# A change to a kernel

A Trainium2 kernel in raw Bass. Each change is traced through the code before it is run; then its result is given, and at the end why.

## The inputs

From the reference program:

~~~python
kernel_name = 'mk_rec_standalone_d1_rec_r8_f56a24'
_drawn_inputs = setup_inputs
def setup_inputs(seed: int=0):
    np.random.seed(seed)
    _w = jnp.asarray
    def _rec_inputs():
        import jax
        import jax.numpy as jnp
        _rk = jax.random.key(seed)
        r_users = jax.random.randint(jax.random.fold_in(_rk, 1), (1024,), 19, 49991, jnp.int32)
        return r_users
    r_users = _rec_inputs()
    def _L0_rec_setup():
        import jax, jax.numpy as jnp
        import numpy as np
        NUM_USERS = 6250
        NUM_ITEMS = 12500
        N_NODES = NUM_USERS + NUM_ITEMS
        NNZ = 250000
        LATENT = 64
        MINI = 16
        N_LAYERS = 3
        BATCH = 1024
        def _propagate(all_emb, rows, cols, vals):
            acc = all_emb
            x = all_emb
            for _ in range(N_LAYERS):
                x = jax.ops.segment_sum(vals[:, None] * x[cols], rows, num_segments=N_NODES)
                acc = acc + x
            return acc / (N_LAYERS + 1)
        def _upsample_nearest(x):
            idx = jnp.arange(LATENT) * MINI // LATENT
            return x[:, idx]
        key = jax.random.key(seed)
        ks = jax.random.split(key, 10)
        return {'emb_user': 0.1 * jax.random.normal(ks[0], (NUM_USERS, LATENT), jnp.float32), 'emb_item': 0.1 * jax.random.normal(ks[1], (NUM_ITEMS, LATENT), jnp.float32), 'bias_user': jnp.zeros((NUM_USERS, 1), jnp.float32), 'bias_item': jnp.zeros((NUM_ITEMS, 1), jnp.float32), 'mm_emb_user': 0.1 * jax.random.normal(ks[2], (NUM_USERS, MINI), jnp.float32), 'mm_emb_item': 0.1 * jax.random.normal(ks[3], (NUM_ITEMS, MINI), jnp.float32), 'graph_vals': jax.random.uniform(ks[4], (NNZ,), jnp.float32) / 32.0, 'users': jax.random.randint(ks[5], (BATCH,), 0, NUM_USERS, jnp.int32), 'graph_rows': jax.random.randint(ks[6], (NNZ,), 0, N_NODES, jnp.int32), 'graph_cols': jax.random.randint(ks[7], (NNZ,), 0, N_NODES, jnp.int32)}
    _L0_rec_all = _L0_rec_setup()
    _L0_rec_in = {k: v for k, v in _L0_rec_all.items() if k in ('emb_user', 'emb_item', 'bias_user', 'bias_item', 'mm_emb_user', 'mm_emb_item', 'graph_vals', 'graph_rows', 'graph_cols')}
    del _L0_rec_all
    return {'r_users': r_users, 'L0_rec_emb_user': _L0_rec_in['emb_user'], 'L0_rec_emb_item': _L0_rec_in['emb_item'], 'L0_rec_bias_user': _L0_rec_in['bias_user'], 'L0_rec_bias_item': _L0_rec_in['bias_item'], 'L0_rec_mm_emb_user': _L0_rec_in['mm_emb_user'], 'L0_rec_mm_emb_item': _L0_rec_in['mm_emb_item'], 'L0_rec_graph_vals': _L0_rec_in['graph_vals'], 'L0_rec_graph_rows': _L0_rec_in['graph_rows'], 'L0_rec_graph_cols': _L0_rec_in['graph_cols']}
def setup_inputs(seed=0):
    import zlib
    import numpy as np
    out = dict(_drawn_inputs(seed))
    spreads = {'L0_rec_bias_user': (0.0, 0.44), 'L0_rec_bias_item': (0.0, 0.1)}
    factors = {'L0_rec_emb_user': 8.0,
     'L0_rec_emb_item': 8.0,
     'L0_rec_mm_emb_user': 8.0,
     'L0_rec_mm_emb_item': 8.0,
     'L0_rec_graph_vals': 8.0}
    for name, (base, spread) in spreads.items():
        noise = np.random.default_rng([zlib.crc32(name.encode()), seed]).standard_normal(out[name].shape)
        drawn = base * np.exp(spread * noise) if base else spread * noise
        out[name] = jnp.asarray(drawn.astype(out[name].dtype))
    for name, factor in factors.items():
        out[name] = (out[name] * factor).astype(out[name].dtype)
    return out
~~~

## The kernel

This version passes the check below. Parts that the changes do not touch are left out, as marked.

~~~python
import itertools
from contextlib import ExitStack
import concourse.bass as bass
from concourse import mybir
FP32 = mybir.dt.float32
BF16 = mybir.dt.bfloat16
I32 = mybir.dt.int32
U16 = mybir.dt.uint16
U8 = mybir.dt.uint8
ALU = mybir.AluOpType
ACT = mybir.ActivationFunctionType
AX = mybir.AxisListType
P = 128
USERS, ITEMS, F, MINI = 6250, 12500, 64, 16
NODES = USERS + ITEMS
NNZ = 250000
BATCH = 1024
LAYERS = 3
TILES = -(-NODES // P)
LOG_N = 18
WIDE = (1 << LOG_N) // P
LOG_WIDE = LOG_N - 7
T = 1960
LAST_E = NNZ - (P - 1) * T
FILL_ROW = 255 * P
LIFT = 24
SENTINEL = -float(1 << 100)
SUPERS = -(-TILES // 2)
BLOCK = 4
CHUNK = P * BLOCK
RUNS = TILES + 2
PAD = BLOCK - 1
PER_SUPER = PAD * (RUNS - 1) + CHUNK - 1
REAL = -(-(NNZ + SUPERS * PER_SUPER) // CHUNK)
DUMMIES = REAL * CHUNK - NNZ
EXTRA = DUMMIES - SUPERS * PER_SUPER
NEVER = 1.0e6
HALF = 64
ROWS_M = 3 * HALF
MWIDE = 16 * ROWS_M
CHUNKS_M = 4 * ROWS_M
SKIP = CHUNKS_M - REAL
CH0 = SKIP // 8 * 8
CHUNKS = CHUNKS_M - CH0
BODIES = CHUNKS // 8
P0 = CH0 // 4
B_FIRST = (2 * HALF * 1024 - DUMMIES) // WIDE
B_EDGE = 2 * HALF * 1024 - DUMMIES - B_FIRST * WIDE
B_LEN = (HALF - B_FIRST) * WIDE
assert CH0 % 4 == 0 and BODIES * 8 == CHUNKS and 0 < B_EDGE < WIDE
PIECE_P = [(P0, HALF, HALF + P0), (HALF, 2 * HALF, 0), (2 * HALF, ROWS_M, 2 * HALF)]
UB = 64
MOST_BLOCKS = (NNZ + SUPERS * (PAD * TILES + PAD)) // BLOCK
UNITS = -(-(MOST_BLOCKS + TILES * UB) // UB)
IU = 8
ITERS = -(-UNITS // IU)
ITERS += ITERS % 2
UNITS = ITERS * IU
UCOLS = -(-UNITS // P)
POSTS = UNITS * UB
ROW = BLOCK * F + BLOCK // 2
HROW = ROW // 2
assert POSTS % P == 0 and (POSTS // P) % 4 == 0
HG = 14
PAIRS = HG // 2
HIST = T // HG
assert HIST * HG == T and HIST % 2 == 0
VALUES = TILES + 1
PASSES = [(k, [j for j in range(k - 1, -1, -1) if j >= 9] if k > LOG_WIDE else [],
           [j for j in range(k - 1, -1, -1) if j < 9 or k <= LOG_WIDE]) for k in range(1, LOG_N + 1)]
WITHIN = {7: 0, 8: 1, 2: 2, 3: 3, 4: 4, 5: 5, 6: 6, 0: 7, 1: 8, 9: 9, 10: 10}
UTILES = -(-USERS // P)
U_LANES = USERS - (UTILES - 1) * P
I_FIRST = UTILES * P - USERS
I_TILES = (NODES // P) - UTILES
I_LAST = NODES - (NODES // P) * P
PIECES = [(UTILES, UTILES + 12), (UTILES + 12, TILES), (0, UTILES)]
TOT_DONE = len(PIECES)
SPLIT = 21
SPLITS = TILES // SPLIT
assert SPLITS * SPLIT == TILES
PARTS = 3
XT = PARTS * F
NB = 500
MT = BATCH // P
def build(nc, users, emb_u, emb_i, bias_u, bias_i, mm_u, mm_i, vals, rows, cols, out):
    lanes_d = nc.dram_tensor("lanes_d", [1, CHUNKS_M * CHUNK], BF16)
    dummies_d = nc.dram_tensor("dummies_d", [1, B_LEN], I32)
    runs_d = nc.dram_tensor("runs_d", [1, CHUNKS_M * P], BF16)
    posts = nc.dram_tensor("posts", [POSTS + CHUNKS * P, ROW], FP32)
    bias_parts = nc.dram_tensor("bias_parts", [3, ITEMS], BF16)
    unit_map = nc.dram_tensor("unit_map", [P, UCOLS], I32)
    user_rows = nc.dram_tensor("user_rows", [P * UTILES, F], FP32)
    out_v = out.rearrange("(p m) n -> p m n", m=MT)
    posts_flat = posts.rearrange("r w -> (r w)")
    with ExitStack() as ctx:
        def sb(name, shape, dt):
            return ctx.enter_context(nc.sbuf_tensor(name, shape, dt))
        def sem(name):
            return ctx.enter_context(nc.semaphore(name))
# ... lines 101 to 127 left out
        def table(a, n, rows_=SUPERS):
            return total[0:rows_, a:a + n]
        W = RUNS + 1
# ... lines 131 to 203 left out
        zeros = sb("zeros", [P, RUNS], FP32)
        nothing = sb("nothing", [P, 512], BF16)
        wide_lane = sb("wide_lane", [P, P, 8], BF16)
        turn_i = sb("turn_i", [P, 8], I32)
# ... lines 208 to 223 left out
        psum = ctx.enter_context(nc.psum_tensor("psum", [P, 8, 512], FP32))
# ... lines 225 to 261 left out
        s_ahead = sem("s_ahead")
        s_lturn = sem("s_lturn")
        s_turned = sem("s_turned")
        s_novals = sem("s_novals")
        s_lanes = sem("s_lanes")
        s_lanesd = sem("s_lanesd")
        s_decoded = sem("s_decoded")
        s_uword = sem("s_uword")
        s_umap = sem("s_umap")
        s_uoff = sem("s_uoff")
        s_x1 = sem("s_x1")
        s_xr = sem("s_xr")
        s_x2 = sem("s_x2")
        s_x3 = sem("s_x3")
        s_taken = sem("s_taken")
        s_clean = sem("s_clean")
        s_idx = [sem(f"s_idx{h}") for h in range(2)]
        s_drow = [sem(f"s_drow{h}") for h in range(2)]
        s_rhot = sem("s_rhot")
        s_found = sem("s_found")
        s_placing = sem("s_placing")
        s_orders = sem("s_orders")
        s_pace = sem("s_pace")
        s_sppace = sem("s_sppace")
        s_ringed = sem("s_ringed")
        s_hots = sem("s_hots")
        s_sent = sem("s_sent")
        s_msg = sem("s_msg")
        s_scat = [sem(f"s_scat{h}") for h in range(2)]
        s_got = [sem(f"s_got{s}") for s in range(2)]
        s_spread = sem("s_spread")
        s_laned = sem("s_laned")
        s_copied = sem("s_copied")
        s_digits = sem("s_digits")
        s_power = sem("s_power")
        s_lows = sem("s_lows")
        s_unit = sem("s_unit")
        s_slots = sem("s_slots")
        s_add = sem("s_add")
        s_tot = sem("s_tot")
        s_who = sem("s_who")
        s_whoidx = sem("s_whoidx")
        s_whobias = sem("s_whobias")
        s_urows = sem("s_urows")
        s_uemb = sem("s_uemb")
        s_ut = sem("s_ut")
        s_stage = sem("s_stage")
        s_it = sem("s_it")
        s_bias = sem("s_bias")
        s_biasp = sem("s_biasp")
        s_biasd = sem("s_biasd")
        s_biast = sem("s_biast")
        s_part1 = sem("s_part1")
        s_rest1 = sem("s_rest1")
        s_part2 = sem("s_part2")
        s_part3 = sem("s_part3")
        s_placed = sem("s_placed")
        s_ustage = sem("s_ustage")
        s_u = sem("s_u")
        s_rate = sem("s_rate")
        s_sig = sem("s_sig")
        s_out = [sem(f"s_out{m}") for m in range(MT)]
        batches = [[(0, UTILES + 4 * n, 4)] for n in range(I_TILES // 4)] + [[(0, UTILES - 1, 1), (1, TILES - 2, 2)]]
        columns = [[(0, I_FIRST + 4 * P * n, 4 * P)] for n in range(I_TILES // 4)] + \
            [[(U_LANES, 0, I_FIRST), (P, ITEMS - I_LAST - P, P + I_LAST)]]
        def piece_of(n):
            return max(k + 1 for k, (a, b) in enumerate(PIECES) for _, t, m in batches[n] if t < b and a < t + m)
        def width(n):
            return sum(k for _, _, k in batches[n]) * P
        def pair(of, bit, way):
            at = WITHIN[bit] if way == 1 or bit < LOG_WIDE else bit - LOG_WIDE
            v = of[:, 0:WIDE].rearrange("p (a w c) -> p a w c", w=2, c=1 << at)
            return [v[:, :, 0, :]], [v[:, :, 1, :]]
        def merged(of, bit, way):
            if way == 2 and bit == 10:
                cuts = ((0, WIDE, WIDE // 2), (WIDE, MWIDE, HALF))
            elif way == 2:
                cuts = ((0, MWIDE, 512 if bit == 9 else 1 << (bit - LOG_WIDE)),)
            else:
                cuts = ((0, MWIDE, 1 << WITHIN[bit]),)
            views = [of[:, a:b].rearrange("p (a w c) -> p a w c", w=2, c=c) for a, b, c in cuts]
            return [v[:, :, 0, :] for v in views], [v[:, :, 1, :] for v in views]
        def group(of, g):
            if g == 2:
                return [of[:, WIDE:MWIDE].rearrange("p (k o s) -> p o k s", o=2, s=HALF)]
            return [of[:, 0:WIDE].rearrange("p (o k s) -> p o k s", o=2, s=P)[:, :, :, g * HALF:(g + 1) * HALF]]
        def by_row(of, p):
            if p == 2 * HALF:
                return of[:, WIDE:MWIDE].rearrange("p (k o s) -> p s o k", o=2, s=HALF)
            s, n = (HALF + P0, HALF - P0) if p == P0 else (0, HALF)
            return of[:, 0:WIDE].rearrange("p (o k s) -> p s o k", o=2, s=P)[:, s:s + n, :, :]
        MSTEPS_HIGH = [16, 15, 14, 13, 12, 11, 10, 9]
        MSTEPS_LOW = [8, 7, 6, 5, 4, 3, 2, 1, 0]
        TURNS = 2 * (LOG_N - LOG_WIDE)
        SORT_STEPS = sum(len(a) + len(b) for _, a, b in PASSES)
        STRETCHES = [(sum(len(b) for k, a, b in PASSES if not a), True)]
        for k, second_way, first_way in PASSES:
            if second_way:
                STRETCHES += [(len(second_way), True), (len(first_way), k < LOG_N)]
        assert sum(n for n, _ in STRETCHES) == SORT_STEPS
        KEY_SORTED = SORT_STEPS + 4 * TURNS
        KEY_M1 = KEY_SORTED + 6
        KEY_HIGH = KEY_M1 + 2 + len(MSTEPS_HIGH)
        KEY_M2 = KEY_HIGH + 6
        KEY_LOW = KEY_M2 + len(MSTEPS_LOW)
        KEY_M3 = KEY_LOW + 6
        LOAD_HIGH = SORT_STEPS + 2 + len(MSTEPS_HIGH)
        LOAD_LOW = LOAD_HIGH + len(MSTEPS_LOW)
# ... lines 370 to 375 left out
        AT_SORTED = (SORT_STEPS + TURNS) % 2
        AT_M1 = 1 - AT_SORTED
        AT_HIGH = (AT_M1 + 1 + len(MSTEPS_HIGH)) % 2
        AT_M2 = 1 - AT_HIGH
        AT_LOW = (AT_M2 + len(MSTEPS_LOW)) % 2
        AT_M3 = 1 - AT_LOW
        AHEADS = SORT_STEPS + 1 + len(MSTEPS_HIGH) + len(MSTEPS_LOW)
        block = ctx.enter_context(nc.Block())
        @block.sync
        def _(sp):
# ... lines 386 to 430 left out
            sp.wait_ge(s_decoded, 1)
            for layer in range(LAYERS):
                done = layer * CHUNKS
                sp.wait_ge(s_x3, (layer + 1) * SPLITS)
                with sp.Fori(0, BODIES) as i:
                    for h in range(2):
                        sp.wait_ge(s_hots, i * 8 + (done + h * 4 + 4))
                        sp.sem_inc(s_sppace, 1)
                        sp.dma_start(idx[h], lanes_d[0:1, bass.ds(i * (8 * CHUNK) + (CH0 + h * 4) * CHUNK, 4 * CHUNK)].broadcast_to([P, 4 * CHUNK])).then_inc(s_idx[h], 16)
                        if layer == 0:
                            sp.wait_ge(s_rhot, i * 2 + (h + 1))
                            sp.sem_inc(s_sppace, 1)
                            sp.dma_start(runs_r[h], runs_d[0:1, bass.ds(i * (8 * P) + (CH0 + h * 4) * P, 4 * P)].broadcast_to([P, 4 * P])).then_inc(s_drow[h], 16)
                for h in range(2):
                    sp.wait_ge(s_scat[h], 64 * BODIES * (layer + 1))
                with sp.Fori(0, ITERS // 2) as i:
                    for s in range(2):
                        sp.wait_ge(s_digits, i * 2 + (layer * ITERS + s + 1))
                        sp.sem_inc(s_sppace, 1)
                        sp.dma_start(got[s], posts_flat[bass.ds(i * (2 * IU * UB * ROW) + s * IU * UB * ROW, IU * UB * ROW)].rearrange(
                            "(u p w) -> p u w", u=IU, w=HROW)).then_inc(s_got[s], 16)
# ... lines 452 to 462 left out
        def _(act):
# ... lines 464 to 469 left out
            def ahead():
                if steps:
                    act.wait_ge(s_load, steps)
                else:
                    act.wait_ge(s_vals, 32)
                    act.wait_ge(s_blank, 4)
                if turns:
                    act.wait_ge(s_lturn, 4 * turns)
                nc.scalar.activation(loads[1 - at][:, 0:WIDE], loads[at][:, 0:WIDE], ACT.Copy).then_inc(s_ahead, 1)
            def mask_of(n):
                act.wait_ge(s_greater, n + 1)
                if n >= 2:
                    act.wait_ge(s_load, n - 1)
                nc.scalar.activation(masks[n % 2].bitcast(FP32), greater[n % 2], ACT.Relu).then_inc(s_mask, 1)
            def bring():
                act.wait_ge(s_load, steps)
                for b in range(4):
                    act.wait_ge(s_turned, 8 * turns + 4 + b + 1)
                    nc.scalar.activation(loads[1 - at][:, b * 512:(b + 1) * 512], psum[:, 4 + b, :],
                                         ACT.Copy).then_inc(s_lturn, 1)
            for count, turn_after in STRETCHES:
                mask_of(steps)
# ... lines 492 to 500 left out
            for b in range(4):
                act.wait_ge(s_turned, TN_M1 + 6 + b + 1)
                nc.scalar.activation(loads[AT_M1][:, b * 512:(b + 1) * 512], psum[:, 6 + b % 2, :], ACT.Copy).then_inc(s_lturn, 1)
            def ahead_m(n, at):
                act.wait_ge(s_load, n)
                nc.scalar.activation(loads[1 - at], loads[at], ACT.Copy).then_inc(s_ahead, 1)
            act.wait_ge(s_novals, 1)
            act.wait_ge(s_lturn, LT_M1)
# ... lines 509 to 512 left out
            for b in range(6):
                act.wait_ge(s_turned, TN_M2 + 6 + b + 1)
                nc.scalar.activation(loads[AT_M2][:, b * 512:(b + 1) * 512], psum[:, 6 + b % 2, :], ACT.Copy).then_inc(s_lturn, 1)
            act.wait_ge(s_lturn, LT_M2)
            for n in range(len(MSTEPS_LOW)):
                ahead_m(LOAD_HIGH + n, (AT_M2 + n) % 2)
            act.wait_ge(s_load, LOAD_LOW)
            for b in range(6):
                act.wait_ge(s_turned, TN_M3 + 6 + b + 1)
                nc.scalar.activation(loads[AT_M3][:, b * 512:(b + 1) * 512], psum[:, 6 + b % 2, :], ACT.Copy).then_inc(s_lturn, 1)
            act.wait_ge(s_decoded, 1)
            act.wait_ge(s_x0, 1)
            act.wait_ge(s_zeroed, 64)
            def cast_one(layer, q):
                a, b = q * SPLIT, (q + 1) * SPLIT
                nc.scalar.activation(xparts[:, a:b, 0, :], new3[:, a:b, :], ACT.Copy).then_inc(s_x1, 1)
            def cast_two(layer, q):
                a, b = q * SPLIT, (q + 1) * SPLIT
                act.wait_ge(s_xr, layer * SPLITS + q + 1)
                nc.scalar.activation(xparts[:, a:b, 1, :], rest[q % 2], ACT.Copy).then_inc(s_x2, 1)
            for layer in range(LAYERS):
                done = layer * CHUNKS
                if layer:
                    act.wait_ge(s_add, layer * ITERS + 2)
                cast_one(layer, 0)
                for q in range(SPLITS):
                    if q + 1 < SPLITS:
                        cast_one(layer, q + 1)
                    cast_two(layer, q)
                with act.Fori(0, BODIES) as i:
                    for n in range(8):
                        h, c = n // 4, n % 4
                        if c == 0:
                            act.wait_ge(s_ringed, i * 2 + (layer * BODIES * 2 + h + 1))
                        act.wait_ge(s_sent, i * 8 + (done + n + 5))
                        for b in range(BLOCK):
                            of = msg[:, n, b // 2 * HROW + b % 2 * F:b // 2 * HROW + b % 2 * F + F]
                            last = nc.scalar.activation(of, psum[:, n, b * F:(b + 1) * F], ACT.Copy,
                                                        scale=vring[:, h, c * BLOCK + b:c * BLOCK + b + 1])
                        last.then_inc(s_msg, 1)
                with act.Fori(0, ITERS // 2) as i:
                    for s in range(2):
                        it = layer * ITERS + s
                        act.wait_ge(s_got[s], i * 16 + (layer * ITERS // 2 + 1) * 16)
                        act.wait_ge(s_unit, i * 2 + (it + 1))
                        nc.scalar.activation(lanes_c[s], lanes_t[s], ACT.Copy).then_inc(s_laned, 1)
                        nc.scalar.activation(high[s], got_high[s], ACT.Copy).then_inc(s_copied, 1)
                        for k, scale in enumerate((2.0 ** -15, 2.0 ** -23)):
                            last = nc.scalar.activation(digits[s][:, k, :].rearrange("p (u w) -> p u w", u=IU), got_byte[s][k],
                                                        ACT.Copy, scale=scale)
                        last.then_inc(s_digits, 1)
            def stage(n):
                act.wait_ge(s_tot, TOT_DONE - len(PIECES) + piece_of(n))
                if n >= 2:
                    act.wait_ge(s_it, n - 1)
                for q, t, k in batches[n]:
                    last = nc.scalar.activation(
                        istage[:, n % 2, q:q + k, :, :],
                        total[:, t * F:(t + k) * F].rearrange("p (t o f) -> p t o f", t=k, o=1).broadcast_to([P, k, 2, F]),
                        ACT.Copy, scale=1.0 / (LAYERS + 1))
                last.then_inc(s_stage, 1)
            def second(n):
                act.wait_ge(s_rest1, n + 1)
                w = width(n)
                if n >= 2:
                    act.wait_ge(s_placed, n - 1)
                nc.scalar.activation(part2[:, n % 2, 0:w], rest1[:, n % 2, 0:w], ACT.Copy).then_inc(s_part2, 1)
            stage(0)
            stage(1)
            for n in range(len(batches)):
                act.wait_ge(s_it, n + 1)
                for c, a, w in columns[n]:
                    last = nc.scalar.activation(items_12[:, a:a + w], psum[:, n % 2, c:c + w], ACT.Copy)
                last.then_inc(s_part1, 1)
                if n >= 1:
                    second(n - 1)
                if n + 2 < len(batches):
                    stage(n + 2)
            second(len(batches) - 1)
            act.wait_ge(s_uemb, 16 * MT)
            nc.scalar.activation(ustage, who_emb.rearrange("p m (o f) -> p m o f", o=1).broadcast_to([P, MT, 2, F]),
                                 ACT.Copy, scale=1.0 / (LAYERS + 1)).then_inc(s_ustage, 1)
            act.wait_ge(s_whobias, 16 * MT)
            act.sem_inc(s_sig, MT)
            def rate(j, first):
                for m in range(MT):
                    act.wait_ge(s_rate, j * MT + (m + 1))
                    if not first:
                        act.wait_ge(s_out[m], j * 16)
                    nc.scalar.activation(rated[:, m, :], psum[:, m, 0:NB], ACT.Sigmoid,
                                         bias=who_bias[:, m:m + 1]).then_inc(s_sig, 1)
            rate(0, True)
            with act.Fori(1, ITEMS // NB) as j:
                rate(j, False)
        @block.gpsimd
        def _(pool):
# ... lines 609 to 619 left out
            def greater_of(j, way):
                low, high = pair(keys[at], j, way)
                if steps:
                    pool.wait_ge(s_key, steps + 4 * turns)
                if steps >= 2:
                    pool.wait_ge(s_mask, steps - 1)
                nc.gpsimd.tensor_tensor(greater[steps % 2].rearrange("p (a c) -> p a c", c=low[0].shape[2]), low[0], high[0],
                                        ALU.subtract).then_inc(s_greater, 1)
# ... lines 628 to 641 left out
            pool.wait_ge(s_zeroed, 64)
            for layer in range(LAYERS):
                done = layer * CHUNKS
                pool.wait_ge(s_taken, (layer + 1) * SPLITS)
                pool.wait_ge(s_x3, (layer + 1) * SPLITS)
                pool.memset(new[:, :], 0.0).then_inc(s_clean, 1)
                with pool.Fori(0, BODIES) as i:
                    for n in range(8):
                        h, c = n // 4, n % 4
                        pool.wait_ge(s_msg, i * 8 + (done + n + 9))
                        pool.sem_inc(s_pace, 1)
                        pool.indirect_dma_start(
                            out=posts[:, :], out_offset=bass.IndirectOffsetOnAxis(ap=dring[:, h, c:c + 1], axis=0),
# ... lines 655 to 666 left out
        def _(dve):
            chain = [0]
            def link(ins):
                chain[0] += 1
                ins.then_inc(s_dve, 1)
                dve.wait_ge(s_dve, chain[0])
# ... lines 673 to 678 left out
            nc.vector.memset(zeros[:, :], 0.0)
            nc.vector.memset(nothing[:, :], 0.0)
            nc.vector.memset(xparts[:, TILES, :, :], 0.0)
            nc.vector.memset(edge_i, (SUPERS << 23) | ((RUNS - 1) << 15))
            link(nc.vector.memset(ones_f[:, :], 1.0))
            dve.wait_ge(s_const, 9)
            dve.sem_inc(s_blank, 1)
            nc.vector.tensor_copy(lane_f[:, 0:1], lane_i[:, :])
            nc.vector.tensor_copy(iota_r[:, :], iota_i[:, :])
# ... lines 688 to 714 left out
            def hot_group(i, s, first):
                if not first:
                    dve.wait_ge(s_hotused, i * 2 + (s - 1))
                of = [b[:, bass.ds(i * (2 * HG) + s * HG, HG)].rearrange("p (g o c) -> p g o c", o=1, c=2) for b in (col_b, row_b)]
                split = SUPERS * HG
                for x, a, n in ((0, 0, SUPERS), (1, split, VALUES)):
                    last = nc.vector.tensor_tensor(hots[s][:, a:a + n * HG].rearrange("p (g v c) -> p g v c", g=PAIRS, c=2),
                                                   of[x].broadcast_to([P, PAIRS, n, 2]),
                                                   value_no[:, 0:n, :].rearrange("p (o v) c -> p o v c", o=1).broadcast_to([P, PAIRS, n, 2]),
                                                   ALU.is_equal)
                last.then_inc(s_hot, 1)
            for s in range(2):
                hot_group(0, s, True)
            with dve.Fori(1, HIST // 2) as i:
                for s in range(2):
# ... lines 730 to 756 left out
            link(nc.vector.tensor_copy(each, each_i))
            dve.sem_inc(s_sums, 1)
            dve.wait_ge(s_above, 1)
            link(nc.vector.tensor_scalar(cum, cum, above, None, ALU.add))
# ... lines 761 to 789 left out
            link(nc.vector.scalar_tensor_tensor(delta[:, 1:TILES + 1], start[:, 1:TILES + 1], -1.0 / BLOCK, blocks[:, 0:TILES], ALU.mult, ALU.add))
            dve.sem_inc(s_delta, 1)
            link(nc.vector.memset(dflat, 0.0))
            dve.wait_ge(s_dturn, 1)
# ... lines 794 to 858 left out
            def short_runs(v):
                if len(v.shape) > 3 or v.shape[2] < 512:
                    return v
                if v.shape[1] > 1:
                    return v.rearrange("p a (x c) -> p x a c", c=256)
                return v.rearrange("p a (y x c) -> p x (a y) c", y=2, c=256)
            def follow(n, aheads, low_v, high_v, low_vto, high_vto, mask):
                dve.wait_ge(s_mask, n + 1)
                dve.wait_ge(s_ahead, aheads)
                for v, to, m in zip(high_v, low_vto, mask):
                    nc.vector.copy_predicated(short_runs(to), short_runs(m), short_runs(v))
                for v, to, m in zip(low_v, high_vto, mask):
                    last = nc.vector.copy_predicated(short_runs(to), short_runs(m), short_runs(v))
                last.then_inc(s_load, 1)
            def order_keys(n, keyed, low, high, low_to, high_to):
                if n:
                    dve.wait_ge(s_key, keyed)
                    dve.wait_ge(s_greater, n)
                nc.vector.tensor_tensor(low_to[0], low[0], high[0], ALU.min)
                nc.vector.tensor_tensor(high_to[0], low[0], high[0], ALU.max).then_inc(s_key, 1)
            late_step = []
            def carry():
                for n, j, way, frm in late_step:
                    low, high = pair(loads[frm], j, way)
                    mask = [masks[n % 2].rearrange("p (a c) -> p a c", c=low[0].shape[2])]
                    follow(n, n + 1, low, high, *pair(loads[1 - frm], j, way), mask)
                late_step.clear()
            def step(j, way):
                order_keys(steps, steps + 4 * turns, *pair(keys[at], j, way), *pair(keys[1 - at], j, way))
                carry()
                late_step.append((steps, j, way, at))
            def bring():
                for b in range(4):
                    dve.wait_ge(s_turned, 8 * turns + b + 1)
                    nc.vector.tensor_copy(keys[1 - at][:, b * 512:(b + 1) * 512], psum[:, 4 + b, :]).then_inc(s_key, 1)
            dve.wait_ge(s_vals, 32)
            for k, second_way, first_way in PASSES:
# ... lines 896 to 908 left out
                else:
                    dve.sem_inc(s_flipped, 1)
                for j in first_way:
                    step(j, 1)
# ... lines 913 to 931 left out
            mask = [mmasks[n % 2][:, 0:16 * HALF].rearrange("p (o k s) -> p o k s", o=2, s=HALF)]
            compare(n, KEY_M1 + 1, group(keys[a], 0), group(keys[b], 2), group(keys[b], 0), group(keys[b], 2), mask, True)
            dve.wait_ge(s_mask, n + 1)
            dve.wait_ge(s_load, n)
# ... lines 936 to 938 left out
            def merge(n, j, way, keyed, at):
                low, high = merged(keys[at], j, way)
                at_m = itertools.accumulate([0] + [v.shape[1] * v.shape[2] for v in low])
                mask = [mmasks[n % 2][:, a:a + v.shape[1] * v.shape[2]].rearrange("p (a c) -> p a c", c=v.shape[2])
                        for a, v in zip(at_m, low)]
                compare(n, keyed, low, high, *merged(keys[1 - at], j, way), mask)
                follow(n, n, *merged(loads[at], j, way), *merged(loads[1 - at], j, way), mask)
# ... lines 946 to 955 left out
            link(nc.vector.tensor_scalar(bits_m, keys[AT_LOW].bitcast(I32), 7, 255, ALU.logical_shift_right, ALU.bitwise_and))
            nc.vector.tensor_copy(lanes_b, bits_m)
            link(nc.vector.tensor_scalar(bits_r, keys[AT_LOW].bitcast(I32).rearrange("p (c b l) -> p c b l", b=BLOCK, l=P)[:, :, 0, :],
                                         15, 255, ALU.logical_shift_right, ALU.bitwise_and))
            nc.vector.tensor_copy(runs_b.rearrange("p (c l) -> p c l", l=P), bits_r).then_inc(s_lanes, 1)
            for b in range(6):
                dve.wait_ge(s_turned, TN_M3 + b + 1)
                nc.vector.tensor_copy(keys[AT_M3][:, b * 512:(b + 1) * 512], psum[:, 6 + b % 2, :]).then_inc(s_key, 1)
            dve.wait_ge(s_key, KEY_M3)
            dve.wait_ge(s_lturn, LT_M3)
            dve.wait_ge(s_lanes, 1)
            key_i, other_i = keys[AT_M3].bitcast(I32), keys[1 - AT_M3].bitcast(I32)
            link(nc.vector.tensor_scalar(bits_m, key_i, P - 1, None, ALU.bitwise_and))
            link(nc.vector.tensor_scalar(other_i, key_i, 23, 255, ALU.logical_shift_right, ALU.bitwise_and))
            flat_v, flat_l = (of[:, :, :].rearrange("p c b -> p (c b)") for of in (vals_m, lanes_m))
            for p, e, s in PIECE_P:
                to = slice((p - P0) * 16, (e - P0) * 16)
                of_rows = "p (s o k) -> p s o k"
                nc.vector.tensor_copy(flat_v[:, to].rearrange(of_rows, o=2, k=8), by_row(loads[AT_M3], p))
                nc.vector.tensor_copy(flat_l[:, to].rearrange(of_rows, o=2, k=8), by_row(bits_m, p))
                to = slice((p - P0) * 4, (e - P0) * 4)
                firsts = slice(0, 8, 4)
                last = nc.vector.tensor_copy(order_m[0:1, to].rearrange(of_rows, o=2, k=2), by_row(other_i, p)[0:1, :, :, firsts])
            link(last)
            link(nc.vector.tensor_scalar(order_m[0:1, :], order_m[0:1, :], 1.0, 0.0, ALU.subtract, ALU.max))
            link(nc.vector.tensor_scalar(order_m[0:1, :], order_m[0:1, :], float(SUPERS - 1), None, ALU.min))
            nc.vector.tensor_scalar(super_x[:, :], order_m[0:1, :], float(2 * XT), None, ALU.mult)
            link(nc.vector.tensor_scalar(super_d, order_m[0:1, :], float(2 * PARTS), None, ALU.mult))
            dve.wait_ge(s_orders, 1)
            nc.vector.tensor_scalar(order_m, order_i, rank_f[:, 0:1], None, ALU.add)
            nc.vector.memset(xparts[:, TILES, :, :], 0.0).then_inc(s_decoded, 1)
            dve.wait_ge(s_uoff, 16)
            dve.sem_inc(s_hots, 8)
            dve.sem_inc(s_rhot, 2)
            dve.sem_inc(s_found, 2)
            dve.sem_inc(s_sent, 4)
            dve.sem_inc(s_msg, 8)
            dve.sem_inc(s_unit, 2)
            dve.sem_inc(s_add, 2)
            dve.sem_inc(s_digits, 2)
            offs = unit_off[:, :].rearrange("o (i u) -> o i u", u=IU)
            nc.vector.tensor_copy(first_off[:, :].rearrange("o (i u) -> o i u", u=1), offs[:, :, 0:1])
            nc.vector.tensor_tensor(slot_off[:, :].rearrange("o (i u) -> o i u", u=IU), offs,
                                    offs[:, :, 0:1].broadcast_to([1, P * UCOLS // IU, IU]), ALU.subtract).then_inc(s_slots, 1)
            dve.wait_ge(s_slots, 1)
            def keep_rest(layer, q):
                a, b = q * SPLIT, (q + 1) * SPLIT
                dve.wait_ge(s_x1, layer * SPLITS + q + 1)
                if q >= 2:
                    dve.wait_ge(s_x3, layer * SPLITS + q - 1)
                nc.vector.tensor_tensor(rest[q % 2], new3[:, a:b, :], xparts[:, a:b, 0, :], ALU.subtract).then_inc(s_xr, 1)
                if layer == 0:
                    nc.vector.tensor_copy(total3[:, a:b, :], new3[:, a:b, :]).then_inc(s_taken, 1)
                else:
                    nc.vector.tensor_tensor(total3[:, a:b, :], total3[:, a:b, :], new3[:, a:b, :], ALU.add).then_inc(s_taken, 1)
            def third_part(layer, q):
                a, b = q * SPLIT, (q + 1) * SPLIT
                dve.wait_ge(s_x2, layer * SPLITS + q + 1)
                dve.wait_ge(s_xr, layer * SPLITS + q + 1)
                nc.vector.tensor_tensor(xparts[:, a:b, 2, :], rest[q % 2], xparts[:, a:b, 1, :], ALU.subtract).then_inc(s_x3, 1)
            for layer in range(LAYERS):
                done = layer * CHUNKS
                dve.wait_ge(s_lanesd, 128)
                keep_rest(layer, 0)
                for q in range(SPLITS):
                    if q + 1 < SPLITS:
                        keep_rest(layer, q + 1)
                    third_part(layer, q)
                dve.wait_ge(s_x3, (layer + 1) * SPLITS)
                def send(i, first):
                    for h in range(2):
                        _, at_x = nc.values_load_multi_w_load_instructions(
                            super_x[0:1, bass.ds(i * 8 + h * 4, 4)], engines=(mybir.EngineType.DVE,), min_val=0,
                            max_val=(SUPERS - 1) * 2 * XT, skip_runtime_bounds_check_because="the chip clamps each above")
                        for c in range(4):
                            n = h * 4 + c
                            dve.wait_ge(s_sent, i * 8 + (done + n + 1))
                            nc.vector.tensor_copy(xt[c], xflat[:, bass.ds(at_x[c], 2 * XT)])
                            if c == 0:
# ... lines 1035 to 1061 left out
                if layer == 0:
                    send(0, True)
                with dve.Fori(0 if layer else 1, BODIES) as i:
                    send(i, False)
                dve.wait_ge(s_clean, layer + 1)
                def prepare(i, s):
                    it = layer * ITERS + s
                    dve.wait_ge(s_laned, i * 2 + (it + 1))
                    dve.wait_ge(s_copied, i * 2 + (it + 1))
                    nc.vector.tensor_scalar(power[s].bitcast(U16), high[s].rearrange("p u w -> p (u w)").bitcast(U16), 0xFF80, None,
                                            ALU.bitwise_and).then_inc(s_power, 1)
                    for q in range(2):
                        nc.vector.tensor_tensor(spread[s][:, q, :, :].rearrange("p l (u e) -> p l u e", e=2),
                                                lanes_c[s][:, 4 * q:4 * q + 4, :].rearrange("p (o u) e -> p o u e", o=1).broadcast_to([P, P, 4, 2]),
                                                wide_lane[:, :, :].rearrange("p l (u e) -> p l u e", e=2), ALU.is_equal).then_inc(s_spread, 1)
                    dve.wait_ge(s_power, i * 2 + (it + 1))
                    dve.wait_ge(s_digits, i * 2 + (it + 3))
                    nc.vector.tensor_tensor(lows[s], digits[s], power[s].rearrange("p (o e) -> p o e", o=1).broadcast_to([P, 2, IU * 2 * F]),
                                            ALU.mult).then_inc(s_lows, 1)
                def add(i, s, at_t):
                    it = layer * ITERS + s
                    dve.wait_ge(s_unit, i * 2 + (it + 3))
                    dve.wait_ge(s_add, i * 2 + (it + 2))
                    tiles = new[:, bass.ds(at_t, IU * F)]
                    nc.vector.tensor_tensor(tiles, tiles, psum[:, s % 2, :], ALU.add).then_inc(s_add, 1)
                def tiles_at(first, n):
                    return nc.values_load_multi_w_load_instructions(
                        first_off[0:1, bass.ds(first, n)], engines=(mybir.EngineType.DVE,), min_val=0,
                        max_val=(TILES - 1) * F, skip_runtime_bounds_check_because="the chip clamps each to (TILES - 1) * F above")[1]
                prepare(0, 0)
                prepare(0, 1)
                add(0, 0, tiles_at(0, 1)[0])
                with dve.Fori(1, ITERS // 2) as i:
                    at_t = tiles_at(i * 2 - 1, 2)
                    prepare(i, 0)
                    add(i, -1, at_t[0])
                    prepare(i, 1)
                    add(i, 0, at_t[1])
                add(ITERS // 2, -1, tiles_at(ITERS - 1, 1)[0])
            dve.wait_ge(s_add, LAYERS * ITERS + 2)
            for a, b in PIECES:
                nc.vector.tensor_tensor(total[:, a * F:b * F], total[:, a * F:b * F], new[:, a * F:b * F],
# ... lines 1104 to 1106 left out
            def third(n):
                dve.wait_ge(s_part2, n + 1)
                for c, a, w in columns[n]:
                    nc.vector.tensor_copy(items_12[F:P, a:a + w], part2[F:P, n % 2, c:c + w])
                    last = nc.vector.tensor_tensor(items_33[:, a:a + w], rest1[:, n % 2, c:c + w],
                                                   part2[:, n % 2, c:c + w], ALU.subtract)
                last.then_inc(s_part3, 1)
                dve.wait_ge(s_part3, n + 1)
                for c, a, w in columns[n]:
                    last = nc.vector.tensor_copy(items_3b[0:F, a:a + w], items_33[0:F, a:a + w])
                last.then_inc(s_placed, 1)
# ... lines 1118 to 1136 left out
        def _(pe):
            pe.wait_ge(s_ready, 1)
            pe.matmul(joint, ones_f[:, 0:SUPERS], zeros[:, 0:TILES], start=True, stop=True, skip_group_check=True)
            split = SUPERS * HG
            with pe.Fori(0, HIST // 2) as i:
                for s in range(2):
# ... lines 1143 to 1145 left out
                    for c in range(HG):
                        last = pe.matmul(joint, by_super[:, c // 2, :, c % 2], by_tile[:, c // 2, 0:TILES, c % 2],
                                         start=False, stop=True, skip_group_check=True)
                    last.then_inc(s_hotused, 1)
            pe.wait_ge(s_sums, 1)
            pe.matmul(above, earlier[0:SUPERS, :], incl[:, TILES - 1:TILES], start=True, stop=True).then_inc(s_above, 1)
            pe.wait_ge(s_blocks, 1)
            pe.matmul(ahead_p, earlier[0:SUPERS, :], blocks[:, 0:TILES], start=True, stop=True)
            pe.matmul(per_tile, ones_f[0:SUPERS, :], blocks[:, 0:TILES], start=True, stop=True).then_inc(s_perrow, 1)
            pe.wait_ge(s_delta, 1)
            pe.transpose(dturn[0], delta[:, 0:P], ident[0:SUPERS, 0:SUPERS])
# ... lines 1157 to 1183 left out
            def room(b, key_from, keyed, load_from):
                if b >= 2:
                    if b - 2 < keyed:
                        pe.wait_ge(s_key, key_from + b - 1)
                    else:
                        pe.wait_ge(s_lturn, load_from + b - 2 - keyed + 1)
            def flat_turn(of, b, q):
                n = 4 * b + q
                return of[:, n * P:(n + 1) * P]
            pe.wait_ge(s_key, KEY_SORTED)
            pe.wait_ge(s_bkeys, 1)
            for b in range(10):
                room(b, KEY_SORTED, 6, 4 * TURNS)
                if b == 6:
                    pe.wait_ge(s_load, SORT_STEPS)
                    pe.wait_ge(s_lturn, 4 * TURNS)
                for q in range(4):
                    if b < 4:
                        of = flat_turn(keys[AT_SORTED], b, q)
                    elif b < 6:
                        of = flat_turn(b_keys, b - 4, q)
                    else:
                        of = flat_turn(loads[AT_SORTED], b - 6, q)
                    last = pe.transpose(psum[:, 6 + b % 2, q * P:(q + 1) * P], of, ident[:, :])
                last.then_inc(s_turned, 1)
            pe.wait_ge(s_key, KEY_HIGH)
            for b in range(12):
                room(b, KEY_HIGH, 6, LT_M1)
                if b == 6:
                    pe.wait_ge(s_load, LOAD_HIGH)
                for q in range(4):
                    last = pe.transpose(psum[:, 6 + b % 2, q * P:(q + 1) * P],
                                        flat_turn((keys if b < 6 else loads)[AT_HIGH], b % 6, q), ident[:, :])
                last.then_inc(s_turned, 1)
            pe.wait_ge(s_key, KEY_LOW)
            for b in range(12):
                room(b, KEY_LOW, 6, LT_M2)
                if b == 6:
                    pe.wait_ge(s_load, LOAD_LOW)
                for q in range(4):
                    last = pe.transpose(psum[:, 6 + b % 2, q * P:(q + 1) * P],
                                        flat_turn((keys if b < 6 else loads)[AT_LOW], b % 6, q), ident[:, :])
                last.then_inc(s_turned, 1)
            for layer in range(LAYERS):
                done = layer * CHUNKS
                if layer:
                    pe.wait_ge(s_add, layer * ITERS + 2)
                else:
                    pe.wait_ge(s_lturn, LT_M3)
                    pe.wait_ge(s_decoded, 1)
                with pe.Fori(0, BODIES) as i:
                    for n in range(8):
                        c = n % 4
                        if layer == 0 and c == 0:
                            h = n // 4
                            _, at_d = nc.values_load_multi_w_load_instructions(
                                super_d[0:1, bass.ds(i * 8 + h * 4, 4)], engines=(mybir.EngineType.PE,), min_val=0,
                                max_val=(SUPERS - 1) * 2 * PARTS, skip_runtime_bounds_check_because="the chip clamps each above")
                            pe.wait_ge(s_rhot, i * 2 + (h + 3))
                            pe.wait_ge(s_found, i * 2 + (h + 1))
                        pe.wait_ge(s_hots, i * 8 + (done + n + 9))
                        pe.wait_ge(s_msg, i * 8 + (done + n + 1))
                        if layer == 0 and c == 0:
                            for m in range(4):
                                for k in range(2):
                                    pe.matmul(psum[:, n, 256 + m * PARTS:256 + (m + 1) * PARTS], rhot[h][:, k, m * P:(m + 1) * P],
                                              dflat[:, bass.ds(at_d[m] + k * PARTS, PARTS)], start=(k == 0), stop=(k == 1))
                        for b in range(BLOCK):
                            for k in range(2):
                                for x in range(PARTS):
                                    last = pe.matmul(psum[:, n, b * F:(b + 1) * F], hot[c][:, k, b * P:(b + 1) * P],
                                                     xt[c][:, (k * PARTS + x) * F:(k * PARTS + x + 1) * F],
                                                     start=(k == 0 and x == 0), stop=(k == 1 and x == PARTS - 1))
                        last.then_inc(s_sent, 1)
                pe.wait_ge(s_msg, done + CHUNKS + 8)
                with pe.Fori(0, ITERS // 2) as i:
                    for s in range(2):
                        it = layer * ITERS + s
                        _, at_u = nc.values_load_multi_w_load_instructions(
                            slot_off[0:1, bass.ds(i * (2 * IU) + s * IU, IU)], engines=(mybir.EngineType.PE,), min_val=0,
                            max_val=(IU - 1) * F, skip_runtime_bounds_check_because="each tile has a unit, so that IU units in a row meet at most IU tiles")
                        pe.wait_ge(s_add, i * 2 + (it + 1))
                        pe.matmul(psum[:, s, :], nothing[:, 0:P], nothing[:, :], start=True, stop=True, skip_group_check=True)
                        for u in range(IU):
                            if u % 4 == 0:
                                pe.wait_ge(s_spread, i * 4 + (it * 2 + u // 4 + 1))
                            for e in range(2):
                                pe.matmul(psum[:, s, bass.ds(at_u[u], F)], spread[s][:, u // 4, :, u % 4 * 2 + e],
                                                 high[s][:, u, e * F:(e + 1) * F], start=False, stop=True, skip_group_check=True)
                        pe.wait_ge(s_lows, i * 2 + (it + 1))
                        for u in range(IU):
                            for e in range(2):
                                for k in range(2):
                                    last = pe.matmul(psum[:, s, bass.ds(at_u[u], F)], spread[s][:, u // 4, :, u % 4 * 2 + e],
                                                     lows[s][:, k, (2 * u + e) * F:(2 * u + e + 1) * F], start=False, stop=True, skip_group_check=True)
                        last.then_inc(s_unit, 1)
            for n in range(len(batches)):
                pe.wait_ge(s_stage, n + 1)
                if n >= 2:
                    pe.wait_ge(s_rest1, n - 1)
                for q in range(width(n) // P):
                    last = pe.transpose(psum[:, n % 2, q * P:(q + 1) * P],
                                        istage[:, n % 2, q, :, :].rearrange("p o f -> p (o f)"), ident[:, :])
                last.then_inc(s_it, 1)
            pe.wait_ge(s_ustage, 1)
            for m in range(MT):
                last = pe.transpose(psum[:, 2 + m // 4, m % 4 * P:(m % 4 + 1) * P],
                                    ustage[:, m, :, :].rearrange("p o f -> p (o f)"), ident[:, :])
            last.then_inc(s_ut, 1)
            pe.wait_ge(s_placed, len(batches))
            pe.wait_ge(s_u, 1)
            pe.wait_ge(s_biast, 16)
            with pe.Fori(0, ITEMS // NB) as j:
                cols_j = bass.ds(j * NB, NB)
                for m in range(MT):
                    pe.wait_ge(s_sig, j * MT + (m + 1))
                    of, rows_m = psum[:, m, 0:NB], slice(m * P, (m + 1) * P)
                    pe.matmul(of, u1[:, rows_m], items_12[:, cols_j], start=True, stop=False)
                    pe.matmul(of, u2[:, rows_m], items_12[:, cols_j], start=False, stop=False)
                    pe.matmul(of, u3[:, rows_m], items_12[:, cols_j], start=False, stop=False)
                    pe.matmul(of, u12[:, rows_m], items_33[:, cols_j], start=False, stop=False)
                    pe.matmul(of, u3b[0:F + 3, rows_m], items_3b[0:F + 3, cols_j], start=False, stop=True).then_inc(s_rate, 1)
_INS = ["r_users", "L0_rec_emb_user", "L0_rec_emb_item", "L0_rec_bias_user", "L0_rec_bias_item",
        "L0_rec_mm_emb_user", "L0_rec_mm_emb_item", "L0_rec_graph_vals", "L0_rec_graph_rows",
        "L0_rec_graph_cols"]
def kernel(**inputs):
    import numpy as _np
    import concourse.bacc as _bacc
    from concourse import mybir as _mybir
    from concourse.bass_utils import run_bass_kernel_spmd as _run
    nc = _bacc.Bacc("TRN2", target_bir_lowering=False, num_devices=1)
    arrays, args = {}, []
    for name in _INS:
        a = _np.ascontiguousarray(inputs[name])
        if name == "L0_rec_bias_item":
            a = a.reshape(-1)
        arrays[name] = a
        args.append(nc.dram_tensor(name, a.shape, _mybir.dt.from_np(a.dtype), kind="ExternalInput").ap())
    args.append(nc.dram_tensor("out", (BATCH, ITEMS), _mybir.dt.float32, kind="ExternalOutput").ap())
# ... lines 1323 to 1326 left out
~~~

## The check

Each version is built for the chip and then run in the instruction-level simulator with its race detector on. The run must end, and the outputs must be finite and agree with the reference within bounds. A version can fail by a data race, a semaphore race, a deadlock, NaN or inf, wrong values, a read of memory that it has not written, or a refusal by the build. The simulator fills memory that was never written with NaN and refuses most reads of bytes that still belong to an earlier tile.

## Change 1, to the kernel above

~~~diff
--- before.py
+++ after.py
@@ -298,6 +298,8 @@
         s_unit = sem("s_unit")
         s_slots = sem("s_slots")
         s_add = sem("s_add")
+        s_marked = sem("s_marked")
+        s_emptied = sem("s_emptied")
         s_tot = sem("s_tot")
         s_who = sem("s_who")
         s_whoidx = sem("s_whoidx")
@@ -550,6 +552,7 @@
                             last = nc.scalar.activation(of, psum[:, n, b * F:(b + 1) * F], ACT.Copy,
                                                         scale=vring[:, h, c * BLOCK + b:c * BLOCK + b + 1])
                         last.then_inc(s_msg, 1)
+                act.wait_ge(s_marked, layer + 1)
                 with act.Fori(0, ITERS // 2) as i:
                     for s in range(2):
                         it = layer * ITERS + s
@@ -561,6 +564,8 @@
                             last = nc.scalar.activation(digits[s][:, k, :].rearrange("p (u w) -> p u w", u=IU), got_byte[s][k],
                                                         ACT.Copy, scale=scale)
                         last.then_inc(s_digits, 1)
+                        act.wait_ge(s_add, i * 2 + (it + 2))
+                        nc.scalar.activation(psum[:, 1 - s, :], nothing[:, :], ACT.Copy).then_inc(s_emptied, 1)
             def stage(n):
                 act.wait_ge(s_tot, TOT_DONE - len(PIECES) + piece_of(n))
                 if n >= 2:
@@ -992,6 +997,7 @@
             dve.sem_inc(s_msg, 8)
             dve.sem_inc(s_unit, 2)
             dve.sem_inc(s_add, 2)
+            dve.sem_inc(s_emptied, 1)
             dve.sem_inc(s_digits, 2)
             offs = unit_off[:, :].rearrange("o (i u) -> o i u", u=IU)
             nc.vector.tensor_copy(first_off[:, :].rearrange("o (i u) -> o i u", u=1), offs[:, :, 0:1])
@@ -1228,6 +1234,7 @@
                 done = layer * CHUNKS
                 if layer:
                     pe.wait_ge(s_add, layer * ITERS + 2)
+                    pe.wait_ge(s_emptied, layer * ITERS + 1)
                 else:
                     pe.wait_ge(s_lturn, LT_M3)
                     pe.wait_ge(s_decoded, 1)
@@ -1256,14 +1263,16 @@
                                                      start=(k == 0 and x == 0), stop=(k == 1 and x == PARTS - 1))
                         last.then_inc(s_sent, 1)
                 pe.wait_ge(s_msg, done + CHUNKS + 8)
+                for s in range(2):
+                    last = pe.matmul(psum[:, s, :], nothing[:, 0:P], nothing[:, :], start=True, stop=True, skip_group_check=True)
+                last.then_inc(s_marked, 1)
                 with pe.Fori(0, ITERS // 2) as i:
                     for s in range(2):
                         it = layer * ITERS + s
                         _, at_u = nc.values_load_multi_w_load_instructions(
                             slot_off[0:1, bass.ds(i * (2 * IU) + s * IU, IU)], engines=(mybir.EngineType.PE,), min_val=0,
                             max_val=(IU - 1) * F, skip_runtime_bounds_check_because="each tile has a unit, so that IU units in a row meet at most IU tiles")
-                        pe.wait_ge(s_add, i * 2 + (it + 1))
-                        pe.matmul(psum[:, s, :], nothing[:, 0:P], nothing[:, :], start=True, stop=True, skip_group_check=True)
+                        pe.wait_ge(s_emptied, i * 2 + (it + 1))
                         for u in range(IU):
                             if u % 4 == 0:
                                 pe.wait_ge(s_spread, i * 4 + (it * 2 + u // 4 + 1))
@@ -1277,6 +1286,7 @@
                                     last = pe.matmul(psum[:, s, bass.ds(at_u[u], F)], spread[s][:, u // 4, :, u % 4 * 2 + e],
                                                      lows[s][:, k, (2 * u + e) * F:(2 * u + e + 1) * F], start=False, stop=True, skip_group_check=True)
                         last.then_inc(s_unit, 1)
+            pe.wait_ge(s_emptied, LAYERS * ITERS + 1)
             for n in range(len(batches)):
                 pe.wait_ge(s_stage, n + 1)
                 if n >= 2:
~~~

### Trace

1. The hunks, in order.
- Two new semaphores, `s_marked` and `s_emptied`.
- ACT: `act.wait_ge(s_marked, layer + 1)` before the gather loop of each layer.
- ACT: at the end of each gather trip, a wait on `s_add` and a Copy of `nothing` (bf16, [128, 512]) into `psum[:, 1 - s, :]`, which increments `s_emptied`.
- DVE: `dve.sem_inc(s_emptied, 1)` among the initial credits.
- PE: at the start of layers 1 and 2, a wait `s_emptied >= layer * ITERS + 1`.
- PE: once per layer, zero matmuls with `start=True` into banks 0 and 1, the last incrementing `s_marked`. The per-trip wait on `s_add` and the per-trip zero matmul go, replaced by a wait on `s_emptied`.
- PE: before the tail, `s_emptied >= LAYERS * ITERS + 1`.

2. Numbers. MOST_BLOCKS = (250000 + 74·444)/4 = 70714. Adding 147·64 = 9408 gives 80122, so there are 1252 units before rounding. ITERS = 157, made even: 158. Let g = layer·158 + 2i + s be the global trip. As 158 is even, trip g uses bank g % 2 = s in every layer.

3. Semaphore values. `s_add` starts at 2 and add g takes it to g+3. `s_unit` starts at 2 and PE trip g takes it to g+3. `s_emptied` starts at 1 and ACT trip g takes it to g+2. The new ACT wait `i * 2 + (it + 2)` is g+2, so add g-1 is complete. That add read bank (g-1) % 2 = 1-s, the very bank that ACT fills. PE trip g waits `s_emptied >= g+1`, reached by ACT trip g-1, which filled bank s.

4. First trips of layer 0. PE marks banks 0 and 1 with zeros and gives `s_marked` = 1. PE trip 0 needs 1, which is the credit, and its bank is zero from the mark. ACT trip 0 needs `s_add >= 2`, also a credit, and copies zeros over bank 1; `s_emptied` = 2 and PE trip 1 goes. ACT trip 1 needs `s_add >= 3`, which is add 0, and clears bank 0; `s_emptied` = 3 and PE trip 2 goes. The index matches.

5. Is there a cycle? ACT trip g now stalls for add g-1. DVE order is prep 0, prep 1, add 0, then prep g before add g-1. Prep g needs `s_laned`, `s_copied` and `s_digits` of ACT trip g (`it + 3` = g+3, from a start of 2). All three are issued before the new wait: `last.then_inc(s_digits, 1)` stands above it. Add g-1 further needs PE trip g-1, which needs `s_emptied >= g` from ACT trip g-2, already passed in ACT's order. PE trip g-1 also needs spread and lows of prep g-1, which precede prep g on DVE. For the middle trip g = 80: ACT 80 waits for add 79, which waits for prep 80 and PE 79, and PE 79 for ACT 78. No edge comes back to the waiting instruction.

6. The last trip, g = 157: ACT waits `s_add >= 159`, which is add 156, made by `add(i, 0, at_t[1])` with i = 78. It clears bank 0 and raises `s_emptied` to 159. PE trip 157 needs 158, from ACT 156. The final `add(ITERS // 2, -1, ...)` then follows without help from ACT.

7. Layer 1. PE waits `s_add >= 160` and `s_emptied >= 159`, so both the last add on bank 1 and the last clear of bank 0 precede the chunk matmuls there. Those matmuls dirty both banks and change their bits. The marks come after `pe.wait_ge(s_msg, done + CHUNKS + 8)`, so ACT has read every message bank. ACT trip 158 cannot clear bank 1 early, since `s_marked >= 2` stands before its loop. Both marks are covered by the one increment: the Trainium skill's TensorE page states that MATMULs complete in program order.

8. What did the removed `s_add >= g+1` wait order? It put add g-2 before bank s was reused. Now PE trip g waits for ACT trip g-1, which waited for that add (`s_add >= g+1`). The order survives through ACT. In layer 0, banks with c = 0 also hold `256 + m * PARTS` results, whose reader is left out. The old first zeroing of bank 0 followed the same `s_msg` wait, with its `s_add` wait met by credits, so this access order is unchanged. Bank 1 holds no such results.

9. Bank conflicts. During ACT's clear of bank 1-s, PE trip g writes bank s and add g reads bank s. PE trip g+1, the next user of bank 1-s, waits for `s_emptied >= g+2`, the increment of that clear itself. No two engines share a bank here.

10. Do the accumulating matmuls start from zero? Each mark covers 128 partitions and 512 columns, so it writes zeros and sets the bits of the whole bank. The Trainium skill's PSUM page says ScalarE writes neither set nor clear these bits and that a seed of 0 is safe either way. Where the bit is set, zero is added to; where it is clear, the product overwrites. No `start=True` falls in banks 0 or 1 between the mark and the end of the layer's gather loop. Columns that no unit hits stay at ACT's zero, so the full 512-column add adds nothing there. Stale sums from trip g-2 are erased by the Copy.

11. Operand legality. A Copy from bf16 SBUF to an fp32 PSUM bank of 512 columns is a 4-byte ScalarE write, which that page allows. `nothing` is memset by DVE in its prologue, and ACT has passed `s_decoded`, long after a linked instruction. PE read the same buffer under that name. No printed line rewrites it.

12. Can a wait on `s_emptied` be met by the wrong increment? It has two sources, the DVE credit and ACT. ACT's first increment follows `s_marked`, hence `s_msg >= CHUNKS + 8`, hence DVE's sends, which stand after the credit in DVE's order. So the credit is always first, and the rest come in ACT order. ACT may run one ahead, taking the value to g+2 before PE asks for g+1; that only clears the other bank. `s_marked` has PE as its only source.

13. Other reuse on ACT: `lanes_c`, `high` and `digits` are still guarded by `s_unit >= g+1`, that is PE trip g-2. DVE's rewrite of `spread[s]` in prep g follows add g-2, which waited for PE trip g-2. Nothing here leaned on the removed wait.

14. The tail. PE waits `s_emptied >= 475`, ACT's last clear of bank 0, before transposes into banks 0 and 1. The last add of bank 1 is ordered by `s_tot`, `stage` and `s_stage`. Two more semaphores sit on about 70 printed names plus some tens in the left-out lines, under the 256 on the core, of which some are reserved.

15. Weighing. No fault was found. The riskiest new access is ACT's overwrite of `psum[:, 1 - s, :]` beside PE and DVE. It is closed behind by `act.wait_ge(s_add, i * 2 + (it + 2))` and ahead by `pe.wait_ge(s_emptied, i * 2 + (it + 1))`. The stall it adds to ACT comes after the digits that DVE needs. The version is expected to pass.

Verdict before the run: it passes the check (chance of passing: 91 in 100).

### Result

The version passed the check.

## Why change 1 passed

A near version deadlocked:

~~~text
DeadlockException: Deadlock detected!
simulate(): machine quiescent with 12 timeline(s) still parked — deadlock:
  Core 0: ACT waits for DVE, DVE waits for ACT.
  The program has branches, so an instruction said to be still to come may never run.
  Core 0: ACT is stuck at I-1677 (Activation, kernel.py:563): s_add (Sem172) is 2 and must be >= 3. DVE I-5411 (TensorTensor, kernel.py:1092) would add 1, but comes 8 instructions after I-5400, where DVE is stuck; 11 more instructions would add to it.
[cut]
~~~

From that version to this one:

~~~diff
--- before.py
+++ after.py
@@ -560,6 +560,4 @@
                         act.wait_ge(s_unit, i * 2 + (it + 1))
                         nc.scalar.activation(lanes_c[s], lanes_t[s], ACT.Copy).then_inc(s_laned, 1)
-                        act.wait_ge(s_add, i * 2 + (it + 2))
-                        nc.scalar.activation(psum[:, 1 - s, :], nothing[:, :], ACT.Copy).then_inc(s_emptied, 1)
                         nc.scalar.activation(high[s], got_high[s], ACT.Copy).then_inc(s_copied, 1)
                         for k, scale in enumerate((2.0 ** -15, 2.0 ** -23)):
@@ -567,4 +565,6 @@
                                                         ACT.Copy, scale=scale)
                         last.then_inc(s_digits, 1)
+                        act.wait_ge(s_add, i * 2 + (it + 2))
+                        nc.scalar.activation(psum[:, 1 - s, :], nothing[:, :], ACT.Copy).then_inc(s_emptied, 1)
             def stage(n):
                 act.wait_ge(s_tot, TOT_DONE - len(PIECES) + piece_of(n))
~~~

The change could most easily have broken at ACT's new `act.wait_ge(s_add, i * 2 + (it + 2))`. In trip g it needs add g-1, and DVE issues that add after `prepare` of trip g: the order is `prepare(0, 0)`, `prepare(0, 1)`, `add(0, 0, ...)`. `prepare` waits for `s_laned`, `s_copied` and `s_digits` of ACT's own trip g. The ACT wait must therefore follow all three increments, and here it stands after `last.then_inc(s_digits, 1)`.

The near version had the wait directly after the `lanes_c` copy, ahead of the `high` copy and the digits. In trip 0 the credit of 2 passes it. In trip 1 it needs 3, exactly the message: `s_add` is 2 and must be >= 3. DVE is parked before the TensorTensor I-5411 that would add 1, likely at the `s_copied` wait of `prepare(0, 1)`, since I-5400 is not identified. ACT holds that copy behind its wait, so neither engine moves.

The deciding rule is in-order waiting on each engine plus DVE's prepare-before-add order, and that order comes from the code. The zeros stay valid because the PSUM page says ScalarE writes leave `has_written` alone and a seed of 0 is safe.

On a chip. No chip run of this version is shown, and a pass in the simulator leaves that open.

The trace in hindsight. Step 5 decided it: it saw that `s_laned`, `s_copied` and `s_digits` of trip g are issued before the new wait, and followed add g-1 back to ACT trip g-2 without a cycle. The near version breaks exactly that order. Recounted: 70714, 80122, 1252 units, 158 trips; waits of 3 at trip 1, 159 at trip 157, 475 at the tail. Step 8 leaves the reader of the `m * PARTS` results unseen, step 11 rests on printed lines only, and step 14's "some tens in the left-out lines" is a guess; the pass settles these for the simulator.

To carry over. When a wait on a later stage's result is added to an engine's loop, list what that stage still needs from the same trip of this engine, and check that every such increment stands above the wait.
